# A change to a kernel

A Trainium2 kernel in Tile for eight cores. Each change is traced through the code before it is run; then its result is given, and at the end why.

## The inputs

From the reference program:

~~~python
kernel_name = 'mk_macaron_d1_jaxref_r4_4f53df'
~~~

The reference program's inputs, by name, type and shape, before any split over the cores:

~~~text
L0_attn_x: bfloat16 [8, 2048, 256]
L0_attn_Uq: bfloat16 [8, 32, 32]
L0_attn_Vq: bfloat16 [8, 32, 32]
L0_attn_bq: bfloat16 [8, 32]
L0_attn_Uk: bfloat16 [8, 32, 32]
L0_attn_Vk: bfloat16 [8, 32, 32]
L0_attn_bk: bfloat16 [8, 32]
L0_attn_Uv: bfloat16 [8, 32, 32]
L0_attn_Vv: bfloat16 [8, 32, 32]
L0_attn_bv: bfloat16 [8, 32]
L0_ffn_w_router: bfloat16 [256]
L0_ffn_W_qkv: bfloat16 [768, 256]
L0_ffn_W_out: bfloat16 [256, 256]
L0_ffn_g1: bfloat16 [256]
L0_ffn_g2: bfloat16 [256]
L0_ffn_W1: bfloat16 [682, 256]
L0_ffn_W2: bfloat16 [682, 256]
L0_ffn_W3: bfloat16 [256, 682]
~~~

## The kernel

This version passes the check below. Parts that the changes do not touch are left out, as marked.

~~~python
import numpy as np
import concourse.bass as bass
import concourse.tile as tile
from concourse import mybir
BF = mybir.dt.bfloat16
F16 = mybir.dt.float16
F32 = mybir.dt.float32
I32 = mybir.dt.int32
ACT = mybir.ActivationFunctionType
ALU = mybir.AluOpType
AX = mybir.AxisListType
P = 128
T = 2048
D = 256
NT = 16
NX = 270
ALLC = ("core_a", "core_b", "hbm")
def input_shard_spec():
    return {"L0_attn_x": (ALLC, None, None)}
def kernel(tc, ins, outs):
    Kern(tc, ins, outs).run()
class Kern:
    def __init__(self, tc, ins, outs):
        self.tc, self.nc = tc, tc.nc
        self.ins = {k[3:]: v for k, v in ins.items()}
        self.out = outs[0]
    SHARED = {"f_P16": "g0", "rv15": "g0", "f_Pb": "g1", "rvf": "g1", "ub": "g4", "f_u": "g4", "wqkv": "g5", "AmT": "g5", "tk_j1": "g6", "f_q0p": "g6", "tk_j2": "g7", "f_q1p": "g7", "xn": "g2", "hn2": "g2", "xnT": "g3", "base": "g3", "raw": "rv"}
    def st(self, shape, dt, name, bufs=None):
        return self.sb.tile(shape, dt, name=name, tag=self.SHARED.get(name, name), bufs=bufs or 1)
    def pm(self, shape, dt=F32, name="pm"):
        return self.psm.tile(shape, dt, name=name, tag="m")
    def psc(self, shape, dt=F32):
        return self.pss.tile(shape, dt, name="sc", tag="sc")
    def copy(self, dst, src, act):
        if act:
            self.nc.scalar.activation(dst, src, ACT.Copy)
        else:
            self.nc.vector.tensor_copy(out=dst, in_=src)
    def rsqrt(self, y, v, shape, tag, steps=3):
        nc = self.nc
        t = self.st(shape, F32, "rs_t" + tag, bufs=2)
        ti = self.st(shape, I32, "rs_i" + tag, bufs=2)
        nc.vector.tensor_scalar(out=ti[:], in0=v.bitcast(I32), scalar1=1, scalar2=None, op0=ALU.logical_shift_right)
        nc.vector.tensor_scalar(out=y.bitcast(I32), in0=ti[:], scalar1=-1.0, scalar2=float(0x5F3759DF), op0=ALU.mult, op1=ALU.add)
        for _ in range(steps):
            nc.vector.scalar_tensor_tensor(out=t[:], in0=y, scalar=-0.5, in1=y, op0=ALU.mult, op1=ALU.mult)
            nc.vector.tensor_tensor(out=t[:], in0=t[:], in1=v, op=ALU.mult)
            nc.vector.scalar_tensor_tensor(out=y, in0=t[:], scalar=1.5, in1=y, op0=ALU.add, op1=ALU.mult)
    def split3(self, dst, src, shape, tag, n=3):
        nc = self.nc
        r = self.st(shape, F32, "sp" + tag, bufs=2)
        cur = src
        for i in range(n):
            nc.vector.tensor_copy(out=dst(i), in_=cur)
            if i < n - 1:
                nc.vector.tensor_tensor(out=r[:], in0=cur, in1=dst(i), op=ALU.subtract)
                cur = r[:]
    def run(self):
        tc, nc = self.tc, self.nc
        with (
            tc.tile_pool(name="sb", bufs=1) as self.sb,
            tc.psum_pool(name="psm", bufs=2) as self.psm,
            tc.psum_pool(name="pss", bufs=2) as self.pss,
            tc.psum_pool(name="psa", bufs=2) as self.psa,
        ):
            self.load()
            self.stats1()
            self.stream()
            self.ffn2()
    def load(self):
        tc, nc, st, ins = self.tc, self.nc, self.st, self.ins
        x = ins["attn_x"][0].rearrange("(p t) d -> p t d", p=P)
        self.xe = xe = st([P, NT, NX], BF, "xe")
        for i in range(4):
            (nc.sync if i % 2 == 0 else nc.scalar).dma_start(out=xe[:, 4 * i : 4 * i + 4, 0:D], in_=x[:, 4 * i : 4 * i + 4, :])
        i128 = np.eye(P, dtype=np.float32)
        tri = np.triu(np.ones((P, P), np.float32), 1)
# ... lines 78 to 83 left out
        W = tbl.shape[1]
        dr = nc.inline_tensor(np.ascontiguousarray(tbl), name="ctab")
        self.ct = ct = st([P, W], F32, "ct")
        nc.sync.dma_start(out=ct[:], in_=dr[:, :])
        self.idf = ct[:, 0:P]
        self.cp, self.cp1 = ct[:, 384:385], ct[:, 385:386]
# ... lines 90 to 93 left out
        uv = st([P, 6, 2, 32], BF, "uv")
        for i, n in enumerate(("Uq", "Vq", "Uk", "Vk", "Uv", "Vv")):
            (nc.sync, nc.scalar)[i % 2].dma_start(out=uv[:, i], in_=ins["attn_" + n][:, :, :].rearrange("(c j) o r -> (j o) c r", c=2))
        bqk_b = st([P, 4], BF, "bqk_b")
        nc.sync.dma_start(out=bqk_b[:, 0:2], in_=ins["attn_bq"][:, :].rearrange("(c j) o -> (j o) c", c=2))
        nc.scalar.dma_start(out=bqk_b[:, 2:4], in_=ins["attn_bk"][:, :].rearrange("(c j) o -> (j o) c", c=2))
        self.bvb = bvb = st([P, D], BF, "bvb")
        nc.sync.dma_start(out=bvb[:], in_=ins["attn_bv"][:, :].rearrange("h o -> (h o)").partition_broadcast(P))
        gb = st([P, 4], BF, "gb")
        nc.sync.dma_start(out=gb[:, 0:2], in_=ins["ffn_g1"][:].rearrange("(c p) -> p c", p=P))
        nc.scalar.dma_start(out=gb[:, 2:4], in_=ins["ffn_g2"][:].rearrange("(c p) -> p c", p=P))
        wqkv = st([P, 6, D], BF, "wqkv")
        nc.sync.dma_start(out=wqkv[:], in_=ins["ffn_W_qkv"][:, :].rearrange("(c p) d -> p c d", p=P))
        wout = st([P, 2, D], BF, "wout")
        nc.scalar.dma_start(out=wout[:], in_=ins["ffn_W_out"][:, :].rearrange("(c p) d -> p c d", p=P))
        raw = st([P, 4608], BF, "raw")
        w12 = raw[:, 0:3072].rearrange("p (i c d) -> p i c d", i=2, c=6)
        nc.gpsimd.memset(w12[:, :, 5, :], 0.0)
        for i, n in enumerate(("ffn_W1", "ffn_W2")):
            nc.sync.dma_start(out=w12[:, i, 0:5], in_=ins[n][0:640, :].rearrange("(c p) d -> p c d", p=P))
            nc.scalar.dma_start(out=w12[0:42, i, 5], in_=ins[n][640:682, :])
        w3 = raw[:, 3072:4608].rearrange("p (c d) -> p c d", c=2)
        nc.gpsimd.memset(w3[:, :, 682:768], 0.0)
        nc.sync.dma_start(out=w3[:, :, 0:682], in_=ins["ffn_W3"][:, :].rearrange("(c p) d -> p c d", p=P))
        self.idb = st([P, P], BF, "idb")
        nc.vector.tensor_copy(out=self.idb[:], in_=self.idf)
# ... lines 120 to 151 left out
        nc.vector.scalar_tensor_tensor(out=self.thr0[:], in0=self.cp, scalar=tw[:, 0:1], in1=self.lo0[:], op0=ALU.mult, op1=ALU.add)
        ub = st([P, 6, 2, 4, 32], BF, "ub")
        for i in range(6):
            nc.gpsimd.tensor_tensor(
                out=ub[:, i], in0=uv[:, i].unsqueeze(2).to_broadcast([P, 2, 4, 32]),
                in1=blk4.unsqueeze(1).unsqueeze(3).to_broadcast([P, 2, 4, 32]), op=ALU.mult)
        self.wat = st([P, 3, 2, P], F16, "wat")
        for i in range(3):
            pt = self.pm([P, 2, P], BF)
            for c in range(2):
                nc.tensor.transpose(pt[:, c], ub[:, 2 * i, c].rearrange("p j r -> p (j r)"), self.idb[:])
            ut = st([P, 2, P], BF, "ut", bufs=2)
            nc.vector.tensor_copy(out=ut[:], in_=pt[:])
            pw = self.pm([P, 2, P])
            for c in range(2):
                nc.tensor.matmul(pw[:, c], ub[:, 2 * i + 1, c].rearrange("p j r -> p (j r)"), ut[:, c], start=True, stop=True)
            nc.vector.tensor_copy(out=self.wat[:, i], in_=pw[:])
        self.wqk = st([P, 2, 2, 16, 32], BF, "wqk")
        nc.gpsimd.memset(self.wqk[:], 0.0)
        self.wv = st([P, 2, D], BF, "wv")
        self.wo = st([P, 2, D], BF, "wo")
# ... lines 173 to 175 left out
        def ev(dst, src, mul=None):
            nonlocal k
            k += 1
            if k % 2:
                nc.scalar.activation(dst, src, ACT.Copy, scale=mul or 1.0)
            elif mul:
                nc.vector.tensor_scalar(out=dst, in0=src, scalar1=mul, scalar2=None, op0=ALU.mult)
            else:
                nc.vector.tensor_copy(out=dst, in_=src)
        def tr(dst_src):
            pt = self.pm([P, 8, P], BF)
            for j, (_, s) in enumerate(dst_src):
                nc.tensor.transpose(pt[:, j], s, self.idb[:])
            return pt
        def ffn_weights():
            for i in range(2):
                yield
                pt = tr([(0, wqkv[:, 2 * i + oc, ic * P : ic * P + P]) for ic in range(2) for oc in range(2)])
                for ic in range(2):
                    ev(self.wqk[:, i, ic, :, 0:16], pt[:, 2 * ic : 2 * ic + 2].rearrange("p a (h e) -> p (a h) e", e=16))
# ... lines 196 to 211 left out
        nc, st = self.nc, self.st
# ... lines 213 to 236 left out
    def ln_score(self, q4, mv, dot, n, tag):
        nc, st = self.nc, self.st
        ve = st([P, n], F32, "lf_ve" + tag, bufs=2)
        m, r, s = (q4[:, i, :] for i in (0, 1, 3))
        nc.vector.tensor_scalar(out=ve[:], in0=mv[:, :, 1], scalar1=1e-5, scalar2=None, op0=ALU.add)
        u = st([P, n], F32, "lf_u" + tag, bufs=2)
        nc.vector.scalar_tensor_tensor(out=u[:], in0=mv[:, :, 0], scalar=self.rc[:, 1:2], in1=dot[:], op0=ALU.mult, op1=ALU.subtract)
        self.rsqrt(r, ve[:], [P, n], tag)
        nc.vector.scalar_tensor_tensor(out=s, in0=u[:], scalar=-1.0, in1=r, op0=ALU.mult, op1=ALU.mult)
        nc.vector.tensor_copy(out=m, in_=mv[:, :, 0])
    def ln_rms(self, q4, mv, n, tag):
        nc, st = self.nc, self.st
        r, rh = q4[:, 1, :], q4[:, 2, :]
        u = st([P, n], F32, "lf_u" + tag, bufs=2)
        w = st([P, n], F32, "lf_w" + tag, bufs=2)
        nc.vector.tensor_tensor(out=w[:], in0=r, in1=r, op=ALU.mult)
        nc.vector.tensor_tensor(out=w[:], in0=w[:], in1=mv[:, :, 1], op=ALU.mult)
        nc.vector.tensor_scalar(out=w[:], in0=w[:], scalar1=1e-6, scalar2=None, op0=ALU.add)
        self.rsqrt(u[:], w[:], [P, n], tag)
        nc.vector.tensor_tensor(out=rh, in0=u[:], in1=r, op=ALU.mult)
    def stats1(self):
        nc, st = self.nc, self.st
        mv = st([P, NT, 2], F32, "mv")
        dot = st([P, NT], F32, "dot")
        self.row_stats(lambda t: self.xe[:, t, 0:D], range(NT), list(range(1, NT, 2)), mv, dot, "A")
        self.q4 = q4 = st([P, 4, NT], F32, "q4")
        self.ln_score(q4, mv, dot, NT, "A")
# ... lines 264 to 271 left out
        nc.vector.tensor_tensor(out=c[:], in0=c[:], in1=a[:], op=ALU.mult)
        self.xn = xn = st([P, NT, D], F16, "xn")
        nmc = st([P, NT], F32, "nmc")
        nc.vector.scalar_tensor_tensor(out=nmc[:], in0=q4[:, 0, :], scalar=-1.0, in1=c[:], op0=ALU.mult, op1=ALU.mult)
        def norm(t):
            if t in (3, 4, 5, 6, 7):
                nc.scalar.activation(xn[:, t], self.xe[:, t, 0:D], ACT.Identity, scale=c[:, t : t + 1], bias=nmc[:, t : t + 1])
            else:
                e = nc.vector if t in (15, 0, 1, 2) else nc.gpsimd
                e.tensor_scalar(out=xn[:, t], in0=self.xe[:, t, 0:D], scalar1=q4[:, 0, t : t + 1], scalar2=c[:, t : t + 1], op0=ALU.subtract, op1=ALU.mult)
        self.norm = norm
        self.mv = mv
    def topk(self, s, background=None):
        nc, st = self.nc, self.st
        sa = [self.psc([P, 8, P]) for _ in range(2)]
        for t in range(NT):
            nc.tensor.matmul(sa[t // 8][:, t % 8], s[:, t : t + 1].to_broadcast([P, P]), self.idf, start=True, stop=True)
        if background:
            background()
        tw, td = self.tw, self.td
        lo, thr = self.lo0, self.thr0
        for it in range(4):
            j1 = st([P, 1024], BF, "tk_j1")
            j2 = st([P, 1024], BF, "tk_j2")
            c1 = st([P, 1], F32, "tk_c1", bufs=2)
            c2 = st([P, 1], F32, "tk_c2", bufs=2)
# ... lines 298 to 303 left out
            pn = self.pm([P, 1])
            nc.tensor.matmul(pn[:], self.onesb[:], ind[:], start=True, stop=True)
            l1 = st([P, 1], F32, "tk_l1", bufs=2)
            nc.vector.scalar_tensor_tensor(out=l1[:], in0=tw[:, it : it + 1], scalar=-1.0 if it < 3 else -4.0, in1=lo[:], op0=ALU.mult, op1=ALU.add)
# ... lines 308 to 317 left out
    def scan(self, m, n):
        nc, st = self.nc, self.st
        sc = st([P, NT], BF, "px_s", bufs=2)
        nc.vector.tensor_tensor_scan(out=sc[:, 0:n], data0=self.ones16[:, 0:n], data1=m[:, 0:n], initial=0.0, op0=ALU.mult, op1=ALU.add)
        return sc
    def onehot(self, slot, name, eng):
        sel = self.st([P, NT, P], BF, name)
        for t in range(NT):
            eng[t % len(eng)].tensor_scalar(out=sel[:, t], in0=self.rowb[:], scalar1=slot[:, t : t + 1], scalar2=None, op0=ALU.is_equal)
        return sel
    def select1(self):
        nc, st = self.nc, self.st
        m = self.topk(self.q4[:, 3, :], lambda: [self.norm(t) for t in [15] + list(range(15))])
        sc = self.scan(m, 15)
        pp = self.pm([P, 3])
        nc.tensor.matmul(pp[:, 0:1], self.trib[:], sc[:, 14:15], start=True, stop=True)
        nc.tensor.matmul(pp[:, 1:2], self.trib[:], m[:, 15:16], start=True, stop=True)
        nc.tensor.matmul(pp[:, 2:3], self.onesb[:], sc[:, 14:15], start=True, stop=True)
        pf = st([P, 3], F32, "s1_pf")
        nc.vector.tensor_copy(out=pf[:], in_=pp[:])
        slot = st([P, NT], F32, "slot")
        slb = st([P, NT], BF, "slb")
        nc.vector.tensor_scalar(out=slot[:, 0:15], in0=sc[:, 0:15], scalar1=pf[:, 0:1], scalar2=None, op0=ALU.add)
        nc.vector.tensor_scalar(out=slot[:, 15:16], in0=pf[:, 1:2], scalar1=pf[:, 2:3], scalar2=1.0, op0=ALU.add, op1=ALU.add)
        mf = st([P, NT], F32, "mf")
        nc.vector.scalar_tensor_tensor(out=mf[:], in0=slot[:], scalar=128.5, in1=m[:], op0=ALU.is_lt, op1=ALU.mult)
        nc.vector.tensor_tensor(out=slb[:], in0=slot[:], in1=mf[:], op=ALU.mult)
        um = st([P, NT], F32, "um")
        nc.vector.tensor_scalar(out=um[:], in0=mf[:], scalar1=-1.0, scalar2=1.0, op0=ALU.mult, op1=ALU.add)
        self.rk = rk = st([P, 1], F32, "rk15")
        nc.vector.tensor_tensor(out=rk[:], in0=self.cp1, in1=pf[:, 1:2], op=ALU.subtract)
        nc.vector.tensor_scalar(out=rk[:], in0=rk[:], scalar1=um[:, 15:16], scalar2=mf[:, 15:16], op0=ALU.mult, op1=ALU.subtract)
        self.slot = slot
        nc.vector.tensor_tensor(out=slot[:], in0=slot[:], in1=mf[:], op=ALU.mult)
        self.slb, self.um = slb, um
        self.Am = st([P, 15, P], BF, "Am")
        self.Dm = st([P, 15, P], BF, "Dm")
        self.xnT = st([P, 2, T], F16, "xnT")
        self.QT = st([P, 2, T], F16, "QT")
        self.KT = st([P, 2, T], F16, "KT")
        self.V = st([P, NT, 8, 33], F16, "V")
        nc.gpsimd.memset(self.V[:, :, :, 32:33], 1.0)
    def perm_block(self, b):
        nc = self.nc
        n = min(4, 15 - 4 * b)
        (nc.gpsimd if b else nc.vector).tensor_tensor(
            out=self.Dm[:, 4 * b : 4 * b + n], in0=self.idb[:].unsqueeze(1).to_broadcast([P, n, P]),
            in1=self.um[:, 4 * b : 4 * b + n].unsqueeze(2).to_broadcast([P, n, P]), op=ALU.mult)
        pb = self.pm([P, 4, P])
        for j in range(n):
            nc.tensor.matmul(pb[:, j], self.slb[:, 4 * b + j : 4 * b + j + 1].to_broadcast([P, P]), self.idb[:], start=True, stop=True)
        nc.vector.tensor_scalar(out=self.Am[:, 4 * b : 4 * b + n], in0=pb[:, 0:n], scalar1=self.rk[:], scalar2=None, op0=ALU.is_equal)
    def permute(self, b, c, act):
        nc = self.nc
        n = min(4, 15 - 4 * b)
        pt = self.pm([P, 4, P])
        cs = slice(c * P, c * P + P)
        nc.tensor.matmul(pt[:, 0:n], self.xn[:, 15, cs], self.Am[:, 4 * b : 4 * b + n], start=True, stop=False, skip_group_check=True)
        for j in range(n):
            nc.tensor.matmul(pt[:, j], self.xn[:, 4 * b + j, cs], self.Dm[:, 4 * b + j], start=False, stop=j == n - 1, skip_group_check=True)
        self.copy(self.xnT[:, c, 512 * b : 512 * b + n * P].rearrange("p (a e) -> p a e", e=P), pt[:, 0:n], act)
    def proj_qk(self, i, c, s0, s1, act):
        nc = self.nc
        dst = (self.QT, self.KT)[i]
        pq = self.pm([P, 512])
        nc.tensor.matmul(pq[:, 0 : s1 - s0], self.wat[:, i, c], self.xnT[:, c, s0:s1], start=True, stop=True)
        b = self.bqk[:, 2 * i + c : 2 * i + c + 1]
        if act:
            nc.scalar.activation(dst[:, c, s0:s1], pq[:, 0 : s1 - s0], ACT.Identity, bias=b)
        else:
            nc.vector.tensor_scalar(out=dst[:, c, s0:s1], in0=pq[:, 0 : s1 - s0], scalar1=b, scalar2=None, op0=ALU.add)
    def proj_v(self, c, t0, n, act):
        nc = self.nc
        pv = self.pm([P, 4, P])
        for j in range(n):
            t = t0 + j
            nc.tensor.matmul(pv[:, j], self.xnT[:, c, t * P : t * P + P], self.wat[:, 2, c], start=True, stop=True)
        self.copy(self.V[:, t0 : t0 + n, 4 * c : 4 * c + 4, 0:32], pv[:, 0:n].rearrange("p t (h e) -> p t h e", e=32), act)
    def stream(self):
        nc, st = self.nc, self.st
        self.mv2 = st([P, NT, 2], F32, "mv2")
        self.dot2 = st([P, NT], F32, "dot2")
        self.q42 = st([P, 4, NT], F32, "q42")
        self.xe2 = st([P, NT, NX], F16, "xe2")
        self.x2 = st([P, NT, D], F32, "x2")
        self.tid = st([P, NT], F32, "tid")
        self.part = {}
        self.acc = {}
        self.pend = []
        self.select1()
        first = [(0, 0), (0, 1), (1, 0), (1, 1), (0, 2), (0, 3), (1, 2), (1, 3)] + [(2, hp) for hp in range(4)]
        rest = [(3, hp) for hp in range(4)]
        lead = [(0, 0, kt) for kt in range(15)]
        units = [(qb, hp, kt) for qb, hp in first[1:] for kt in range(15)]
        late = [(qb, hp, 15) for qb, hp in sorted(first)] + [(qb, hp, kt) for qb, hp in rest for kt in range(NT)]
        for b in range(4):
            n = min(4, 15 - 4 * b)
            self.perm_block(b)
            self.permute(b, 0, False)
            self.proj_qk(1, 0, 512 * b, 512 * b + n * P, b == 0)
            if b == 0:
                self.proj_qk(0, 0, 0, 512, False)
            self.proj_v(0, 4 * b, n, False)
            for u in lead[4 * b : 4 * b + 4]:
                self.unit(u)
        side = self.side_early()
        n = 0
        for i, u in enumerate(units):
            self.unit(u)
            n -= 1
            if n <= 0:
                n = next(side, 1000)
        for _ in side:
            pass
        side = self.side_late()
        for u in late:
            self.unit(u)
            next(side, None)
        for _ in side:
            pass
        self.unit(None)
    def unit(self, u):
        nc, st = self.nc, self.st
        if u:
            qb, hp, kt = u
            ps = self.psc([P, 2, 512])
            for hh in range(2):
                h = 2 * hp + hh
                rg = slice(32 * (h % 4), 32 * (h % 4) + 32)
                nc.tensor.matmul(ps[:, hh], self.KT[rg, h // 4, kt * P : kt * P + P], self.QT[rg, h // 4, qb * 512 : qb * 512 + 512], start=True, stop=True)
            pt = st([P, 2, 512], BF, "pt", bufs=4)
            exp = nc.scalar.activation(pt[:], ps[:], ACT.Exp, scale=float(1.0 / np.sqrt(32.0)))
            self.pend.append((u, pt))
        while len(self.pend) > (2 if u else 0):
            (qb, hp, kt), pt = self.pend.pop(0)
            early = qb < 3
            first = kt == 0 or (early and kt == 15)
            last = kt == 15 or (early and kt == 14)
            if first:
                self.acc[qb, hp] = self.psa.tile([P, 2, 4, 33], F32, name="acc", tag="acc")
            a = self.acc[qb, hp]
            for hh in range(2):
                for q in range(4):
                    nc.tensor.matmul(a[:, hh, q], pt[:, hh, q * P : q * P + P], self.V[:, kt, 2 * hp + hh], start=first and hh == 0 and q == 0, stop=last, skip_group_check=True)
            if last and kt == 14:
                pa = self.part[qb, hp] = st([P, 2, 4, 33], F32, "part%d%d" % (qb, hp))
                nc.vector.tensor_copy(out=pa[:], in_=a[:])
            elif last:
                self.finish_pair(qb, hp, a)
    def finish_pair(self, qb, hp, a):
        nc, st = self.nc, self.st
        v = a
        if (qb, hp) in self.part:
            v = self.part[qb, hp]
            nc.vector.tensor_tensor(out=v[:], in0=a[:], in1=v[:], op=ALU.add)
        v = v[:].rearrange("p h q e -> p q h e")
        rc = st([P, 4, 2], F32, "oa_rc", bufs=2)
        nc.vector.reciprocal(out=rc[:], in_=v[:, :, :, 32])
        on = st([P, 4, 2, 32], F32, "oa_n", bufs=2)
        nc.vector.tensor_tensor(out=on[:], in0=v[:, :, :, 0:32], in1=rc[:].unsqueeze(3).to_broadcast([P, 4, 2, 32]), op=ALU.mult)
        dst = self.x2[:, 4 * qb : 4 * qb + 4, 64 * hp : 64 * hp + 64]
        nc.vector.tensor_tensor(out=dst, in0=dst, in1=on[:].rearrange("p j h e -> p j (h e)"), op=ALU.add)
        if hp == 3:
            self.finish_block(qb)
    def side_early(self):
        nc, st = self.nc, self.st
        self.proj_qk(0, 0, 512, 1024, False)
        yield 1
        for b in range(4):
            n = min(4, 15 - 4 * b)
            self.permute(b, 1, False)
            yield 1
            self.proj_qk(1, 1, 512 * b, 512 * b + n * P, False)
            yield 1
            if b < 2:
                self.proj_qk(0, 1, 512 * b, 512 * b + 512, False)
                yield 1
            self.proj_v(1, 4 * b, n, False)
            yield 1
        for c in range(2):
            for b in (2, 3):
                self.proj_qk(0, c, 512 * b, min(512 * b + 512, 1920), False)
                yield 1
        q4 = self.q4
        self.ln_rms(q4, self.mv, NT, "A")
        self.split3(lambda i: self.xe[:, :, 256 + 4 * i : 260 + 4 * i].rearrange("p t q -> p q t"), q4[:], [P, 4, NT], "A")
        yield 1
        self.sel = self.onehot(self.slot, "sel", [nc.gpsimd])
        yield 1
        for _ in self.ffn1():
            yield 3
        for t in range(8):
            self.residual(t)
            yield 1
    def side_late(self):
        nc, st = self.nc, self.st
        for t in range(8, 15):
            self.residual(t)
            yield
        pr = self.pm([P, P])
        nc.tensor.matmul(pr[:], self.rk[:].to_broadcast([P, P]), self.idf, start=True, stop=True)
        rkb = st([P, P], BF, "rkb")
        nc.vector.tensor_copy(out=rkb[:], in_=pr[:])
        yield
        self.AmT = st([P, 15, P], BF, "AmT")
        for t in range(15):
            nc.gpsimd.tensor_scalar(out=self.AmT[:, t], in0=rkb[:], scalar1=self.slot[:, t : t + 1], scalar2=None, op0=ALU.is_equal)
            yield
    def gather(self, sel, xe, ncol):
        nc = self.nc
        pg = self.pm([P, ncol])
        for t in range(NT):
            nc.tensor.matmul(pg[:], sel[:, t], xe[:, t, 0:ncol], start=t == 0, stop=t == NT - 1)
        return pg
    def two(self, dst, src, prec, scale=None):
        nc = self.nc
        if prec:
            if scale is None:
                nc.vector.tensor_copy(out=dst[:, 0], in_=src)
                nc.vector.tensor_tensor(out=dst[:, 1], in0=src, in1=dst[:, 0], op=ALU.subtract)
            else:
                nc.vector.tensor_scalar(out=dst[:, 0], in0=src, scalar1=scale, scalar2=None, op0=ALU.mult)
                nc.vector.scalar_tensor_tensor(out=dst[:, 1], in0=src, scalar=scale, in1=dst[:, 0], op0=ALU.mult, op1=ALU.subtract)
        else:
            nc.scalar.activation(dst[:, 0], src, ACT.Copy, scale=scale if scale is not None else 1.0)
    def trans2(self, src, prec, scales):
        nc, st = self.nc, self.st
        dst = st([P, 2, 2, P], BF, "tr2", bufs=2)
        pt = self.pm([P, 2, P], F32 if prec else BF)
        for c in range(2):
            nc.tensor.transpose(pt[:, c], src[:, c * P : c * P + P], self.idf if prec else self.idb[:])
        if scales is None:
            self.two(dst[:].rearrange("p h c s -> p h (c s)"), pt[:].rearrange("p c s -> p (c s)"), prec)
        else:
            for c in range(2):
                self.two(dst[:, :, c], pt[:, c], prec, scales[c])
        return dst
    def rows(self, pg):
        nc, st = self.nc, self.st
        xg = st([P, NX], F32, "xg")
        nc.vector.tensor_copy(out=xg[:], in_=pg[:])
        qs = st([P, 4], F32, "qs")
        nc.vector.tensor_reduce(out=qs[:], in_=xg[:, 256:268].rearrange("p (i q) -> p q i", q=4), axis=AX.X, op=ALU.add)
        xs = st([P, D], F32, "f_xs")
        nc.vector.tensor_scalar(out=xs[:], in0=xg[:, 0:D], scalar1=qs[:, 0:1], scalar2=qs[:, 1:2], op0=ALU.subtract, op1=ALU.mult)
        return xg, qs, xs
    def ffn(self, xs, hT, s, prec):
        nc, st = self.nc, self.st
# ... lines 566 to 568 left out
        pb = self.pm([P, P])
        nc.tensor.matmul(pb[:], s.to_broadcast([P, P]), self.idf, start=True, stop=True)
        mk = st([P, 2, P], BF, "f_mk")
        nc.vector.tensor_scalar(out=mk[:, 0], in0=pb[:], scalar1=s, scalar2=-30000.0, op0=ALU.is_lt, op1=ALU.mult)
# ... lines 573 to 576 left out
        for i in range(2):
            pq = self.pm([P, 4, P])
            for oc in range(4):
                for n, (ic, h) in enumerate(ops):
                    nc.tensor.matmul(pq[:, oc], self.wqk[:, i, ic].rearrange("p a e -> p (a e)")[:, oc * P : oc * P + P], hT[:, h, ic], start=n == 0, stop=n == len(ops) - 1)
            q = st([P, 4, P], dt, "f_q%d%s" % (i, tg))
            if i == 0:
                nc.vector.tensor_scalar(out=q[:], in0=pq[:], scalar1=0.25, scalar2=None, op0=ALU.mult)
            else:
                self.copy(q[:], pq[:], not prec)
            qk.append(q)
            yield
        qT, kT = qk
        pv = self.pm([P, D])
        for n, (ic, h) in enumerate(ops):
            nc.tensor.matmul(pv[:], hT[:, h, ic], self.wv[:, ic], start=n == 0, stop=n == len(ops) - 1)
        if prec:
            v17 = st([P, 2, 16, 17], F16, "f_v16")
            nc.gpsimd.memset(v17[:, 0, :, 16:17], 1.0)
            nc.gpsimd.memset(v17[:, 1, :, 16:17], 0.0)
            src = pv[:].rearrange("p (h e) -> p h e", e=16)
            nc.vector.tensor_copy(out=v17[:, 0, :, 0:16], in_=src)
            nc.vector.tensor_tensor(out=v17[:, 1, :, 0:16], in0=src, in1=v17[:, 0, :, 0:16], op=ALU.subtract)
        else:
            v17 = st([P, 1, 16, 17], BF, "f_vb")
            nc.gpsimd.memset(v17[:, 0, :, 16:17], 1.0)
            nc.scalar.activation(v17[:, 0, :, 0:16], pv[:].rearrange("p (h e) -> p h e", e=16), ACT.Copy)
        yield
        def scores(j0, which, extra):
            if prec:
                ps = [self.pm([P, 4, P]) for _ in range(2)]
            else:
                t = self.psc([P, 2, 4, P])
                ps = [t[:, 0], t[:, 1]]
            rgs = [slice(32 * (j0 + i), 32 * (j0 + i) + 32) for i in range(2)]
            for i in range(2):
                nc.tensor.matmul(ps[i][:] if prec else ps[i], self.idb[:], mk[:, which].unsqueeze(1).to_broadcast([P, 4, P]), start=True, stop=False, skip_group_check=True)
            if extra is not None:
                for i in range(2):
                    nc.tensor.matmul(ps[i][:] if prec else ps[i], self.onesb[rgs[i], :], extra[rgs[i]], start=False, stop=False, skip_group_check=True)
            a, b = (qT, kT) if which == 0 else (kT, qT)
            for c in range(4):
                for i in range(2):
                    nc.tensor.matmul(ps[i][:, c], a[rgs[i], c], b[rgs[i], c], start=False, stop=c == 3, skip_group_check=True)
            return ps if prec else t
        mx = st([P, 4, 32], BF, "f_mx")
        nc.gpsimd.memset(mx[:], 0.0)
        for j0 in (0, 2):
            ps = scores(j0, 0, None)
            if prec:
                for i in range(2):
                    nc.vector.tensor_reduce(out=mx[:, j0 + i, 0:4], in_=ps[i][:], axis=AX.X, op=ALU.max)
            else:
                nc.vector.tensor_reduce(out=mx[:, j0 : j0 + 2, 0:4], in_=ps[:], axis=AX.X, op=ALU.max)
            yield
        pmx = self.pm([P, P], BF)
# ... lines 633 to 636 left out
        PT = st([P, 2, 4, 4, P], F16, "f_P16") if prec else st([P, 1, 4, 4, P], BF, "f_Pb")
        for j0 in (0, 2):
            ps = scores(j0, 1, mT)
            if prec:
                for i in range(2):
                    pf32 = st([P, 4, P], F32, "f_P32", bufs=2)
                    nc.scalar.activation(pf32[:], ps[i][:], ACT.Exp)
                    nc.vector.tensor_copy(out=PT[:, 0, j0 + i], in_=pf32[:])
                    nc.vector.tensor_tensor(out=PT[:, 1, j0 + i], in0=pf32[:], in1=PT[:, 0, j0 + i], op=ALU.subtract)
            else:
                nc.scalar.activation(PT[:, 0, j0 : j0 + 2], ps[:], ACT.Exp)
            yield
        po = self.pm([P, 16, 17])
        pairs = [(0, 0), (0, 1), (1, 0)] if prec else [(0, 0)]
        for h in range(16):
            for n, (a, b) in enumerate(pairs):
                nc.tensor.matmul(po[:, h], PT[:, a, h % 4, h // 4], v17[:, b, h], start=n == 0, stop=n == len(pairs) - 1)
        rcp = st([P, 16], F32, "f_rc")
        nc.vector.reciprocal(out=rcp[:], in_=po[:, :, 16])
# ... lines 656 to 659 left out
        pa = self.pm([P, D])
        for n, (ic, h) in enumerate(ops):
            nc.tensor.matmul(pa[:], oT[:, h, ic], self.wo[:, ic], start=n == 0, stop=n == len(ops) - 1)
        self.y = y = st([P, D], F32, "f_y")
        nc.vector.tensor_tensor(out=y[:], in0=pa[:], in1=xs, op=ALU.add)
# ... lines 665 to 674 left out
        yield
        u = st([P, 2, 6, P], BF, "f_u")
        for k in range(2):
            oc0, oc1 = 3 * k, 3 * k + 3
            ab = []
            for i in range(2):
                pab = self.pm([P, 3, P])
                for oc in range(oc0, oc1):
                    for n, (ic, h) in enumerate(ops):
                        nc.tensor.matmul(pab[:, oc - oc0], self.w12t[:, i, ic, oc * P : oc * P + P], hT[:, h, ic], start=n == 0, stop=n == len(ops) - 1)
                ab.append(pab)
            yield
            th = st([P, 3, P], F32, "f_th", bufs=2)
            nc.scalar.activation(th[:], ab[0][:], ACT.Tanh, scale=0.5)
            nc.vector.scalar_tensor_tensor(out=th[:], in0=th[:], scalar=1.0, in1=ab[0][:], op0=ALU.add, op1=ALU.mult)
            if prec:
                nc.vector.tensor_tensor(out=th[:], in0=th[:], in1=ab[1][:], op=ALU.mult)
                nc.gpsimd.tensor_copy(out=u[:, 0, oc0:oc1], in_=th[:])
                nc.gpsimd.tensor_tensor(out=u[:, 1, oc0:oc1], in0=th[:], in1=u[:, 0, oc0:oc1], op=ALU.subtract)
            else:
                nc.vector.tensor_tensor(out=u[:, 0, oc0:oc1], in0=th[:], in1=ab[1][:], op=ALU.mult)
            yield
        pf = self.pm([P, D])
        ops = [(oc, h) for oc in range(6) for h in hl]
        for n, (oc, h) in enumerate(ops):
            nc.tensor.matmul(pf[:], u[:, h, oc], self.w3t[:, oc], start=n == 0, stop=n == len(ops) - 1)
        nc.vector.tensor_tensor(out=y[:], in0=pf[:], in1=y[:], op=ALU.add)
        yield
    def ffn1(self):
        nc, st = self.nc, self.st
        yield from self.ffn_weights()
        pg = self.gather(self.sel, self.xe, NX)
        xg, qs, xs = self.rows(pg)
        yield
        h0 = st([P, D], F32, "f_h0")
        nc.vector.tensor_scalar(out=h0[:], in0=xg[:, 0:D], scalar1=qs[:, 0:1], scalar2=qs[:, 2:3], op0=ALU.subtract, op1=ALU.mult)
        hT = self.trans2(h0[:], True, [self.g[:, c : c + 1] for c in range(2)])
        yield
        yield from self.ffn(xs[:], hT, qs[:, 3:4], True)
        y = self.y
        x1 = self.x2[:, 15, :]
        nc.vector.scalar_tensor_tensor(out=x1, in0=y[:], scalar=0.5, in1=xg[:, 0:D], op0=ALU.mult, op1=ALU.add)
        nc.vector.scalar_tensor_tensor(out=self.tid[:, 15:16], in0=xg[:, 268:269], scalar=16.0, in1=xg[:, 269:270], op0=ALU.mult, op1=ALU.add)
        bs = st([P, 6], F32, "bs", bufs=4)
        mv = st([P, 2], F32, "mvs")
        nc.vector.bn_stats(out=bs[:], in_=x1)
        nc.vector.bn_aggr(out=mv[:], in_=bs[:])
        rr = st([P, 1], F32, "rrs")
        nc.vector.tensor_scalar(out=mv[:, 1:2], in0=mv[:, 1:2], scalar1=1e-5, scalar2=None, op0=ALU.add)
        self.rsqrt(rr[:], mv[:, 1:2], [P, 1], "f")
        xl = st([P, D], F16, "xl")
        nc.vector.tensor_scalar(out=xl[:], in0=x1, scalar1=mv[:, 0:1], scalar2=rr[:], op0=ALU.subtract, op1=ALU.mult)
        yield
        pt = self.pm([P, 2, P])
        idh = st([P, P], F16, "idh")
        nc.vector.tensor_copy(out=idh[:], in_=self.idf)
        for c in range(2):
            nc.tensor.matmul(pt[:, c], xl[:, c * P : c * P + P], idh[:], start=True, stop=True)
        nc.vector.tensor_copy(out=self.xnT[:, :, 1920:2048], in_=pt[:])
        nc.vector.tensor_tensor(out=x1, in0=x1, in1=self.bvb[:], op=ALU.add)
        yield
        for c in range(2):
            for i in (1, 0):
                self.proj_qk(i, c, 1920, 2048, False)
            self.proj_v(c, 15, 1, False)
            yield
    def residual(self, t):
        nc, st = self.nc, self.st
        pg = self.pm([P, NX])
        nc.tensor.matmul(pg[:], self.Dm[:, t], self.xe[:, t], start=True, stop=False)
        nc.tensor.matmul(pg[:], self.Am[:, t], self.xe[:, 15], start=False, stop=True)
        st8 = st([P, 16], F32, "r_st", bufs=2)
        nc.vector.tensor_reduce(out=st8[:, 0:4], in_=pg[:, 256:268].rearrange("p (i q) -> p q i", q=4), axis=AX.X, op=ALU.add)
        nc.vector.tensor_scalar(out=st8[:, 4:5], in0=st8[:, 1:2], scalar1=0.5, scalar2=1.0, op0=ALU.mult, op1=ALU.add)
        nc.vector.scalar_tensor_tensor(out=st8[:, 5:6], in0=st8[:, 0:1], scalar=-0.5, in1=st8[:, 1:2], op0=ALU.mult, op1=ALU.mult)
        nc.vector.tensor_scalar(out=self.x2[:, t], in0=pg[:, 0:D], scalar1=st8[:, 4:5], scalar2=st8[:, 5:6], op0=ALU.mult, op1=ALU.add)
        nc.vector.tensor_scalar(out=st8[:, 6:7], in0=pg[:, 268:269], scalar1=16.0, scalar2=None, op0=ALU.mult)
        nc.vector.tensor_tensor(out=self.tid[:, t : t + 1], in0=st8[:, 6:7], in1=pg[:, 269:270], op=ALU.add)
        nc.gpsimd.tensor_tensor(out=self.x2[:, t], in0=self.x2[:, t], in1=self.bvb[:], op=ALU.add)
    def finish_block(self, qb):
        nc, st = self.nc, self.st
        ts = slice(4 * qb, 4 * qb + 4)
        tail = qb == 3
        if qb == 0:
            self.hn2 = st([P, NT, D], BF, "hn2")
            self.base = st([P, NT, D], BF, "base")
        self.row_stats(lambda t: self.x2[:, t], range(4 * qb, 4 * qb + 4), [13, 15] if tail else [], self.mv2, self.dot2, "B")
        q, mv = self.q42[:, :, ts], self.mv2[:, ts]
        self.ln_score(q, mv, self.dot2[:, ts], 4, "B")
        if tail:
            self.m2 = self.topk(self.q42[:, 3, :])
        self.ln_rms(q, mv, 4, "B")
        for t in range(4 * qb, 4 * qb + 4):
            nc.gpsimd.tensor_scalar(out=self.hn2[:, t], in0=self.x2[:, t], scalar1=self.q42[:, 0, t : t + 1], scalar2=self.q42[:, 2, t : t + 1], op0=ALU.subtract, op1=ALU.mult)
        self.split3(lambda i: self.xe2[:, ts, 256 + 4 * i : 260 + 4 * i].rearrange("p t q -> p q t"), q, [P, 4, 4], "B")
        ii = st([P, 3, 4], I32, "fb_i", bufs=2)
        nc.vector.tensor_copy(out=ii[:, 0], in_=self.tid[:, ts])
        nc.vector.tensor_scalar(out=ii[:, 1], in0=ii[:, 0], scalar1=4, scalar2=None, op0=ALU.logical_shift_right)
        nc.vector.tensor_scalar(out=ii[:, 2], in0=ii[:, 0], scalar1=15, scalar2=None, op0=ALU.bitwise_and)
        nc.vector.tensor_copy(out=self.xe2[:, ts, 268:270].rearrange("p t q -> p q t"), in_=ii[:, 1:3])
        ab = st([P, 2, 4], F32, "fb_ab", bufs=2)
        nc.vector.tensor_scalar(out=ab[:, 0], in0=q[:, 1], scalar1=0.5, scalar2=1.0, op0=ALU.mult, op1=ALU.add)
        nc.vector.scalar_tensor_tensor(out=ab[:, 1], in0=q[:, 0], scalar=-0.5, in1=q[:, 1], op0=ALU.mult, op1=ALU.mult)
        for j in range(4):
            t = 4 * qb + j
            nc.gpsimd.tensor_copy(out=self.xe2[:, t, 0:D], in_=self.x2[:, t])
            nc.vector.tensor_scalar(out=self.base[:, t], in0=self.x2[:, t], scalar1=ab[:, 0, j : j + 1], scalar2=ab[:, 1, j : j + 1], op0=ALU.mult, op1=ALU.add)
        n = 3 if tail else 4
        rv = self.exchange(self.base[:, 4 * qb : 4 * qb + n], [P, n, D], "rv")
        o = self.out[:, :, :].rearrange("r (p t) d -> p r t d", p=P)
        nc.sync.dma_start(out=o[:, :, 4 * qb : 4 * qb + n, :], in_=rv[:])
    def exchange(self, src, shape, tag):
        tc = self.tc
        rv = self.st([P, 8] + list(shape[1:]), BF, tag)
        with tc.collective(replica_groups=[list(range(8))], shared_outs=[rv[:]], sems=1) as cc:
            (sem,) = cc.sems
            inc = cc.remote_dma_broadcast_einops(rv[:], src, remote_sem=sem, repeat="R p n f -> S p R n f")
            cc.wait_inc(sem, inc, acquire=[rv[:]])
        return rv
    def scatter(self, rv, j, tag):
        tc, nc, st = self.tc, self.nc, self.st
        ids = st([P, 8], I32, tag + "_id")
        for r in range(8):
            nc.vector.tensor_scalar(out=ids[:, r : r + 1], in0=rv[:, r, j, 256:258].bitcast(I32), scalar1=float(T * r), scalar2=None, op0=ALU.add)
        flat = self.out[:, :, :].rearrange("b t d -> (b t) d")
        for r in range(8):
            d = nc.gpsimd.indirect_dma_start(
                out=flat, out_offset=bass.IndirectOffsetOnAxis(ap=ids[:, r : r + 1], axis=0),
                in_=rv[:, r, j, 0:D], in_offset=None)
            d = d.ins if hasattr(d, "ins") else d.inst
            tc.declare_no_dep(d, group=tag, reason="the cores' rows are disjoint")
            tc.add_to_no_dep_group(tag, d)
    def ffn2(self):
        nc, st = self.nc, self.st
        m = self.m2
        sc = self.scan(m, 16)
        pp = self.pm([P, 1])
        nc.tensor.matmul(pp[:], self.trib[:], sc[:, 15:16], start=True, stop=True)
        slot = st([P, NT], F32, "slot2")
        nc.vector.scalar_tensor_tensor(out=slot[:], in0=sc[:], scalar=pp[:, 0:1], in1=m[:], op0=ALU.add, op1=ALU.mult)
        sel = self.onehot(slot, "sel", [nc.vector])
        ph = self.pm([P, 2, P])
        for c in range(2):
            for t in range(NT):
                nc.tensor.matmul(ph[:, c], self.hn2[:, t, c * P : c * P + P], sel[:, t], start=t == 0, stop=t == NT - 1)
        hT = st([P, 2, 2, P], BF, "tr2", bufs=2)
        for c in range(2):
            nc.scalar.activation(hT[:, 0, c], ph[:, c], ACT.Copy, scale=self.g[:, c : c + 1])
        pg = self.gather(sel, self.xe2, NX)
        xg, qs, xs = self.rows(pg)
        for _ in self.ffn(xs[:], hT, qs[:, 3:4], False):
            pass
        y = self.y
# ... lines 828 to 834 left out
        for t in range(15):
            nc.tensor.matmul(p15[:], self.AmT[:, t], self.base[:, t], start=t == 0, stop=t == 14)
        nc.scalar.activation(r15[:, 0, 0:D], p15[:], ACT.Copy)
        nc.gpsimd.memset(r15[:, 0, 256:258], 0.0)
        nc.gpsimd.tensor_copy(out=r15[:, 1, 0:D], in_=self.base[:, 15])
        nc.vector.tensor_copy(out=r15[:, 1, 256:258].bitcast(I32), in_=self.tid[:, 15:16])
        rv = self.exchange(r15[:], [P, 2, 258], "rv15")
        o = self.out[:, :, :].rearrange("r (p t) d -> p r t d", p=P)
        nc.sync.dma_start(out=o[:, :, 15, :], in_=rv[:, :, 0, 0:D])
        self.scatter(rv, 1, "s15")
        rf = self.exchange(fin[:], [P, 1, 258], "rvf")
        self.scatter(rf, 0, "fin")
~~~

## The check

Each version is built for the chip and then run in the instruction-level simulator with its race detector on. The run must end, and the outputs must be finite and agree with the reference within bounds. A version can fail by a data race, a semaphore race, a deadlock, NaN or inf, wrong values, a read of memory that it has not written, or a refusal by the build. The simulator fills memory that was never written with NaN and refuses most reads of bytes that still belong to an earlier tile. Tile gives a tile its slot at its first write; tiles of one tag take their slots in the order in which the code first writes them, while other ready work may be reordered; a deadlock over slots is found when the kernel is built.

## Change 1, to the kernel above

~~~diff
--- before.py
+++ after.py
@@ -24,7 +24,7 @@
         self.tc, self.nc = tc, tc.nc
         self.ins = {k[3:]: v for k, v in ins.items()}
         self.out = outs[0]
-    SHARED = {"f_P16": "g0", "rv15": "g0", "f_Pb": "g1", "rvf": "g1", "ub": "g4", "f_u": "g4", "wqkv": "g5", "AmT": "g5", "tk_j1": "g6", "f_q0p": "g6", "tk_j2": "g7", "f_q1p": "g7", "xn": "g2", "hn2": "g2", "xnT": "g3", "base": "g3", "raw": "rv"}
+    SHARED = {"f_P16": "g0", "rv15": "g0", "f_Pb": "g1", "rvf": "g1", "ub": "g4", "f_u": "g4", "wqkv": "g5", "AmT": "g5", "tk_j1": "g6", "f_q0p": "g6", "tk_j2": "g7", "f_q1p": "g7", "xn": "g2", "hn2": "g2", "xnT": "g3", "base": "g3", "raw": "rv", "f_h0": "g8", "f_h2p": "g8"}
     def st(self, shape, dt, name, bufs=None):
         return self.sb.tile(shape, dt, name=name, tag=self.SHARED.get(name, name), bufs=bufs or 1)
     def pm(self, shape, dt=F32, name="pm"):
@@ -405,11 +405,14 @@
         self.acc = {}
         self.pend = []
         self.select1()
-        first = [(0, 0), (0, 1), (1, 0), (1, 1), (0, 2), (0, 3), (1, 2), (1, 3)] + [(2, hp) for hp in range(4)]
-        rest = [(3, hp) for hp in range(4)]
+        self.pad, self.zq = {}, []
         lead = [(0, 0, kt) for kt in range(15)]
-        units = [(qb, hp, kt) for qb, hp in first[1:] for kt in range(15)]
-        late = [(qb, hp, 15) for qb, hp in sorted(first)] + [(qb, hp, kt) for qb, hp in rest for kt in range(NT)]
+        units = [(0, 1, kt) for kt in range(15)]
+        for qb, c in ((1, 0), (0, 1), (1, 1), (2, 0), (2, 1)):
+            units += [(qb, 2 * c + i, kt) for i in range(2) for kt in range(15)]
+        for n, qb in ((135, 0), (154, 1)):
+            units[n:n] = [(qb, hp, 15) for hp in range(4)]
+        late = [(3, 0, kt) for kt in range(NT)] + [(2, hp, 15) for hp in range(4)] + [(3, hp, kt) for hp in range(1, 4) for kt in range(NT)]
         for b in range(4):
             n = min(4, 15 - 4 * b)
             self.perm_block(b)
@@ -417,6 +420,7 @@
             self.proj_qk(1, 0, 512 * b, 512 * b + n * P, b == 0)
             if b == 0:
                 self.proj_qk(0, 0, 0, 512, False)
+                self.pad_q(0, 0)
             self.proj_v(0, 4 * b, n, False)
             for u in lead[4 * b : 4 * b + 4]:
                 self.unit(u)
@@ -436,6 +440,18 @@
         for _ in side:
             pass
         self.unit(None)
+    def pad_q(self, qb, c):
+        nc = self.nc
+        n = len(self.pad)
+        if n < 3:
+            z = self.st([P, 4, 512], F16, "qz%d" % n)
+            nc.gpsimd.memset(z[:], 0.0)
+            self.zq.append(z)
+        z = self.zq[n % 3]
+        for j in range(4):
+            rg = slice(32 * j, 32 * j + 32)
+            nc.vector.tensor_copy(out=z[rg, j], in_=self.QT[rg, c, 512 * qb : 512 * qb + 512])
+        self.pad[qb, c] = z
     def unit(self, u):
         nc, st = self.nc, self.st
         if u:
@@ -443,6 +459,9 @@
             ps = self.psc([P, 2, 512])
             for hh in range(2):
                 h = 2 * hp + hh
+                if not (kt == 15 and qb < 3):
+                    nc.tensor.matmul(ps[:, hh], self.KT[:, h // 4, kt * P : kt * P + P], self.pad[qb, h // 4][:, h % 4], start=True, stop=True)
+                    continue
                 rg = slice(32 * (h % 4), 32 * (h % 4) + 32)
                 nc.tensor.matmul(ps[:, hh], self.KT[rg, h // 4, kt * P : kt * P + P], self.QT[rg, h // 4, qb * 512 : qb * 512 + 512], start=True, stop=True)
             pt = st([P, 2, 512], BF, "pt", bufs=4)
@@ -481,39 +500,53 @@
             self.finish_block(qb)
     def side_early(self):
         nc, st = self.nc, self.st
+        n = lambda b: min(4, 15 - 4 * b)
         self.proj_qk(0, 0, 512, 1024, False)
         yield 1
+        self.pad_q(1, 0)
+        self.permute(0, 1, False)
+        yield 1
+        self.permute(1, 1, False)
+        yield 1
+        self.proj_qk(0, 1, 0, 512, False)
+        yield 1
         for b in range(4):
-            n = min(4, 15 - 4 * b)
-            self.permute(b, 1, False)
+            if b < 2:
+                self.permute(b + 2, 1, False)
+                yield 1
+            self.proj_qk(1, 1, 512 * b, 512 * b + n(b) * P, False)
             yield 1
-            self.proj_qk(1, 1, 512 * b, 512 * b + n * P, False)
+            self.proj_v(1, 4 * b, n(b), False)
             yield 1
-            if b < 2:
-                self.proj_qk(0, 1, 512 * b, 512 * b + 512, False)
-                yield 1
-            self.proj_v(1, 4 * b, n, False)
+            if b == 0:
+                self.pad_q(0, 1)
+        for qb, c in ((1, 1), (2, 0), (2, 1)):
+            self.proj_qk(0, c, 512 * qb, 512 * qb + 512, False)
             yield 1
-        for c in range(2):
-            for b in (2, 3):
-                self.proj_qk(0, c, 512 * b, min(512 * b + 512, 1920), False)
-                yield 1
         q4 = self.q4
         self.ln_rms(q4, self.mv, NT, "A")
         self.split3(lambda i: self.xe[:, :, 256 + 4 * i : 260 + 4 * i].rearrange("p t q -> p q t"), q4[:], [P, 4, NT], "A")
         yield 1
         self.sel = self.onehot(self.slot, "sel", [nc.gpsimd])
         yield 1
-        for _ in self.ffn1():
-            yield 3
-        for t in range(8):
+        for i, _ in enumerate(self.ffn1()):
+            if i == 12:
+                self.pad_q(1, 1)
+            if i == 24:
+                self.pad_q(2, 0)
+            yield 2
+        for c in range(2):
+            self.proj_qk(0, c, 1536, 2048, False)
+            yield 2
+        self.pad_q(2, 1)
+        for t in range(15):
             self.residual(t)
-            yield 1
+            yield 2
+        self.pad_q(3, 0)
+        yield 2
     def side_late(self):
         nc, st = self.nc, self.st
-        for t in range(8, 15):
-            self.residual(t)
-            yield
+        self.pad_q(3, 1)
         pr = self.pm([P, P])
         nc.tensor.matmul(pr[:], self.rk[:].to_broadcast([P, P]), self.idf, start=True, stop=True)
         rkb = st([P, P], BF, "rkb")
@@ -734,8 +767,7 @@
         nc.vector.tensor_tensor(out=x1, in0=x1, in1=self.bvb[:], op=ALU.add)
         yield
         for c in range(2):
-            for i in (1, 0):
-                self.proj_qk(i, c, 1920, 2048, False)
+            self.proj_qk(1, c, 1920, 2048, False)
             self.proj_v(c, 15, 1, False)
             yield
     def residual(self, t):
@@ -780,9 +812,11 @@
             nc.gpsimd.tensor_copy(out=self.xe2[:, t, 0:D], in_=self.x2[:, t])
             nc.vector.tensor_scalar(out=self.base[:, t], in0=self.x2[:, t], scalar1=ab[:, 0, j : j + 1], scalar2=ab[:, 1, j : j + 1], op0=ALU.mult, op1=ALU.add)
         n = 3 if tail else 4
-        rv = self.exchange(self.base[:, 4 * qb : 4 * qb + n], [P, n, D], "rv")
         o = self.out[:, :, :].rearrange("r (p t) d -> p r t d", p=P)
-        nc.sync.dma_start(out=o[:, :, 4 * qb : 4 * qb + n, :], in_=rv[:])
+        for i in range(0, n, 2):
+            t0, t1 = 4 * qb + i, 4 * qb + min(i + 2, n)
+            rv = self.exchange(self.base[:, t0:t1], [P, t1 - t0, D], "rv")
+            nc.sync.dma_start(out=o[:, :, t0:t1, :], in_=rv[:])
     def exchange(self, src, shape, tag):
         tc = self.tc
         rv = self.st([P, 8] + list(shape[1:]), BF, tag)
~~~

### Trace

1. Hunks in order.
 - `SHARED`: `f_h0` and `f_h2p` move to one tag `g8`, one slot.
 - `stream`: new order of `units` and `late`; `self.pad`, `self.zq` added; `pad_q(0, 0)` after the first Q projection.
 - `pad_q`: three tiles `qz0..qz2`, [P,4,512] F16, rotated by `n % 3`.
 - `unit`: a full 128-row matmul against the padded Q, except for kt 15 with qb < 3.
 - `side_early`/`side_late`: permutes, projections, pads and residuals reordered, `yield 3` becomes `yield 2`, all 15 residuals come early.
 - `ffn1`: the Q projection of columns 1920:2048 is removed.
 - `finish_block`: the exchange goes in pieces of at most two t's, still tag `rv`.

2. The unit list. `units` starts with (0,1) at 0-14, (1,0),(1,1) at 15-44, (0,2),(0,3) at 45-74, (1,2),(1,3) at 75-104, (2,0),(2,1) at 105-134, then (2,2),(2,3). The first insertion puts (0,hp,15) at 135-138, so (2,2) fills 139-153. The second puts (1,hp,15) at 154-157, and (2,3) follows at 158-172. Does an insertion split an `acc` group? Both fall on boundaries between groups of 15, and a kt 15 unit is both `first` and `last`. No group is split, and two `acc` slots suffice.

3. The side schedule. The counter starts at 0, so the side runs after unit 0 and then after each unit while it yields 1.
 - Unit 0: Q(c0, 512:1024). Unit 1: `pad_q(1,0)`, `permute(0,1)`. Unit 2: `permute(1,1)`. Unit 3: Q(c1, 0:512).
 - Units 4-6: `permute(2,1)`, K and V of block 0 for c1. Unit 7: `pad_q(0,1)`, `permute(3,1)`. Units 8-13: K and V of blocks 1-3.
 - Units 14-16: Q (1,1),(2,0),(2,1). Unit 17: the statistics. Unit 18: onehot. Item j of `ffn1` runs after unit 19+2j.

 Needs: (1,0) at unit 15 has its pad from unit 1; (0,2) at unit 45 has z2, K and V by 13. Each projection reads an `xnT` range whose permute is already traced, for example Q(c1, 1024:1536) at 16 after `permute(2,1)` at 4.

4. Is a padded tile overwritten while units still need it? The order is (0,0)z0, (1,0)z1, (0,1)z2, (1,1)z0, (2,0)z1, (2,1)z2, (3,0)z0, (3,1)z1.
 - (1,1) at item 12, unit 43: the (0,0) readers end at unit 14; first use is 75.
 - (2,0) at item 24, unit 67: the (1,0) readers end at 44; first use is 105.
 - With N items in `ffn1`, (2,1) comes at 23+2N and must follow 74 and precede 139: N from 26 to 57.
 - (3,0) comes at about 53+2N, after 104: also N of at least 26, or at the drain before `late`.
 - (3,1) comes after late unit 0; the (2,0) readers ended at 134, and its first use is (3,2).

5. How large is N? Printed yields: six in `ffn1` itself, thirteen in `ffn`, and two from the printed loop of `ffn_weights`, so at least 21. The rest of `ffn_weights` (the V, output, W1, W2 and W3 transposes) and parts of `ffn` are left out. The weights alone are 24 transposes for W1/W2 and 12 for W3, at most eight per `tr` tile, so more yields are natural, but their number is not printed. The constants 12 and 24 also assume N above 24. Nothing printed contradicts the window; this remains the open count.

6. The kt 15 units and the finishes. (0,0,15) is traced at 135 and popped at 137. KT and V for 1920:2048 come at the end of `ffn1`, before 19+2N. `residual(3)` is at 29+2N, before 137 for N up to 53; `residual(7)` is at 37+2N, before 156. Inside step 4's window these hold for N from 26 to 53. `finish_block(0)` then takes `hn2` on `xn`'s slot and `base` on `xnT`'s. The last `xn` reader is `permute(3,1)` at unit 7; the last `xnT` readers are `proj_qk(0, c, 1536, 2048, False)` at 19+2N and 21+2N, ahead of 140. The slots pass on in code order.

7. Late order: (3,0) complete, then (2,0..3,15), then (3,1..3). `part` of (2,3) is written before (2,3,15) is popped, as sixteen units lie between. `finish_block(2)` fires on (2,3) and `finish_block(3)` on (3,3), each after its other three heads. `self.tid` and `self.x2` for 8-14 come from the residuals in `side_early`, t=15 from `ffn1`.

8. Removed Q projection at 1920:2048. Who writes those bytes now? `proj_qk(0, c, 1536, 2048, False)` runs after `ffn1` wrote `xnT[:, :, 1920:2048]`, and before `pad_q(3, 0)` and `pad_q(3, 1)`. The width 512 fits one PSUM bank.

9. Padded product. `z` is zeroed whole, then row group j is written only in plane j. A rotated tile keeps the same zero places, since j and `rg` never change. `KT[:, h // 4, ...]` has all 128 rows written by a full projection, so zeros meet finite values. K is 128, the output is [128,512] fp32, one bank per `hh`; the two `hh` lie in separate banks. The sum equals the 32-row one.

10. Legality of the copies. Each has one SBUF input and an output on the same 32 partitions, starts at 0/32/64/96, F16 to F16. The Trainium skill's hang case for consecutive Vector instructions needs two SBUF tensor inputs in different quadrants; these copies have one. The Pool memset and the Vector writes overlap in bytes, so Tile orders them, and it orders the write-after-read by the matmuls likewise.

11. The split exchange. A full block gives pieces of two and two, the tail two and one. `rv` is [P,8,2,256] or [P,8,1,256]; the source `base[:, t0:t1]` has the same n. Does the second piece overwrite `rv` before its DMA out? It is a new tile of a one-slot tag, so it waits for the first tile's readers, the store included, and the remote writers are held by the `tc.collective` with `shared_outs`. Every core runs the same sequence, so the order cannot cross. The n=1 form also appears as `rvf`.

12. PSUM `m` slots held across a yield. `ab` holds both `m` tiles over a yield in `ffn`. Units between use `sc` and `acc`; `finish_block(0)`, the first to interleave, comes after `ffn1` in the window. No cyclic wait arises.

13. `g8`. `f_h0` is read last in `trans2`'s transposes, before `ffn` starts. `f_h2p` is named only in left-out lines of `ffn`, later in order, so one slot passes from one to the other.

14. Space. Added: 3 × 4096 = 12288 bytes. `rv` was 8·4·256·2 = 16384; now `raw` sets it, 4608·2 = 9216, saving 7168; `g8` saves up to 1024. Net growth is about 4096 bytes per partition. The printed large tiles give roughly 190 KiB against about 208 usable; the total cannot be formed with left-out tiles, but nothing shows an overflow.

15. Forecast. The riskiest new access is the reuse of the three padded tiles, closed by code order plus `self.zq.append(z)` and `z = self.zq[n % 3]` inside the schedule of steps 3-4. The remaining doubts are the unseen yield count and the unseen part of the space. No printed line leads to a fault, so the version is expected to pass.

Verdict before the run: it passes the check (chance of passing: 79 in 100).

### Result

The version passed the check.

## Why change 1 passed

A near version read memory that it had not written, or went out of bounds:

~~~text
concourse.bass_interp.WorkerFailure: Worker process crashed during simulation: 1 (exit code 1), 2 (exit code 1), 3 (exit code 1), 4 (exit code 1), 5 (exit code 1), 6 (exit code 1), 7 (exit code 1), 8 (exit code 1)
Worker 1 raised RuntimeError: Attempt to read data for sbuf tensor qz0_1651 (id: 237) accessed memory that's potentially conflicting with
- qz0_551 (line 29, id: 159)
(The other workers' errors are in this exception's `raised`, and on stderr.)
~~~

From that version to this one:

~~~diff
--- before.py
+++ after.py
@@ -406,5 +406,5 @@
         self.pend = []
         self.select1()
-        self.pad = {}
+        self.pad, self.zq = {}, []
         lead = [(0, 0, kt) for kt in range(15)]
         units = [(0, 1, kt) for kt in range(15)]
@@ -444,7 +444,9 @@
         nc = self.nc
         n = len(self.pad)
-        z = self.st([P, 4, 512], F16, "qz%d" % (n % 3))
         if n < 3:
+            z = self.st([P, 4, 512], F16, "qz%d" % n)
             nc.gpsimd.memset(z[:], 0.0)
+            self.zq.append(z)
+        z = self.zq[n % 3]
         for j in range(4):
             rg = slice(32 * j, 32 * j + 32)
~~~

The easiest place to break is the second use of a padded tile. The scores matmul reads all 128 rows of `self.pad[qb, h // 4][:, h % 4]`, while `pad_q` writes only the diagonal blocks `z[rg, j]`. The other three quarters must be zeros already in the same tile.

The near version called `self.st(...)` on every `pad_q`, yet ran the memset only for `n < 3`. The fourth call, (1,1), therefore made a new `qz0` tile whose off-diagonal bytes it never wrote. The message names the pair: a read of `qz0_1651` conflicts with `qz0_551`. The reader is likely the first (1,2) scores matmul. The rule comes from the check and the message: most reads of bytes that belong to an earlier tile are refused under a new one. On a chip the old zeros may still have lain there; not run.

Here `self.zq.append(z)` keeps three tiles and `z = self.zq[n % 3]` writes into the same one. Plane j and `rg` never change, so its zeros stay valid under that name. Tile orders each rewrite after the earlier matmul reads, and code order puts each rewrite after the last old reader, provided `ffn1` yields often enough. Its printed yields come to at least 21, and the schedule needs at least 26.

The trace in hindsight. The forecast was right. Steps 9 and 15 decide it: the zero places of a rotated tile survive, through `self.zq.append(z)`.

Step 7 is false in one count: "sixteen units lie between". Between (2,3,14) and (2,3,15) stand sixteen (3,0) units and three kt 15 units, nineteen; its order still holds.

The schedule recounts: item j after unit 19+2j, (2,1) at 23+2N, N from 26. Step 5 could count only 21 printed yields; N rests on left-out lines and on the constant 24. The pass settles that the schedule and the space of step 14 sufficed. Step 13 guessed where `f_h2p` is used, and step 11 leaned on the builder for the peers' writes into `rv`; the run found no fault there.

To carry over. When an initialisation runs only for the first uses of a rotating buffer, check that later uses take the same tile object: a new tile of the same tag does not inherit the bytes it leaves unwritten, and the simulator refuses most reads of them.
